# A change to a kernel

A Trainium2 kernel in raw Bass. Each change is traced through the code before it is run; then its result is given, and at the end why.

## The inputs

From the reference program:

~~~python
kernel_name = 'mk_audio_tower_d2_tok_audfeat1024_r4_3ebbc2'
~~~

The reference program's inputs, by name, type and shape:

~~~text
x: float32 [64, 375, 256]
L0_tok_conv_w: float32 [256, 256, 2]
L0_tok_conv_b: float32 [256]
L0_tok_ln_gamma: float32 [256]
L0_tok_ln_beta: float32 [256]
L0_attn_qkv_proj: float32 [768, 256]
L0_attn_qkv_bias: float32 [768]
L0_attn_out_proj: float32 [256, 256]
L0_attn_out_bias: float32 [256]
L0_ffn_w_gate: float32 [704, 256]
L0_ffn_w_up: float32 [704, 256]
L0_ffn_w_down: float32 [256, 704]
L1_attn_omega: float32 [64, 64]
L1_attn_wq: float32 [1024, 256]
L1_attn_wk: float32 [1024, 256]
L1_attn_wv: float32 [1024, 256]
L1_attn_wo: float32 [256, 1024]
L1_attn_bo: float32 [256]
L1_ffn_ln_gamma: float32 [256]
L1_ffn_ln_beta: float32 [256]
L1_ffn_fc1_q: int32 [256, 1024]
L1_ffn_fc1_scales: float32 [2, 1024]
L1_ffn_fc1_bias: float32 [1024]
L1_ffn_fc2_q: int32 [1024, 256]
L1_ffn_fc2_scales: float32 [8, 256]
L1_ffn_fc2_bias: float32 [256]
~~~

## The kernel

This version passes the check below. Parts that the changes do not touch are left out, as marked.

~~~python
import numpy as np
from contextlib import ExitStack
import concourse.bass as bass
from concourse import mybir
fp32 = mybir.dt.float32
fp32r = mybir.dt.float32r
int32 = mybir.dt.int32
ALU = mybir.AluOpType
ACT = mybir.ActivationFunctionType
AX = mybir.AxisListType
BATCH, SEQ, DM = 64, 375, 256
TOK = (SEQ + 1) // 2
EPS = 1e-5
KC = DM // 128
# ... lines 15 to 17 left out
F0 = 704
GW = F0 // 2
BLOCK = 16
F0C = [(c * 128, min(128, F0 - c * 128)) for c in range((F0 + 127) // 128)]
GROUPS = (F0 + 127) // 128
# ... lines 23 to 38 left out
NT = QT * 128
# ... lines 40 to 47 left out
def wait_for(eng, sem, count, last, per=1):
    if isinstance(count, int):
        count = min(count, last)
        if count <= 0:
            return
    eng.wait_ge(sem, count * per)
class Steps:
    def __init__(self, eng, sem, tile, per):
        self.eng, self.sem, self.base, self.n, self.per = eng, sem, tile * per, 0, per
    def add(self, instruction):
        instruction.then_inc(self.sem, 1)
        self.n += 1
    def wait(self):
        self.eng.wait_ge(self.sem, self.base + self.n)
# ... lines 62 to 64 left out
    def end(self):
        assert self.n == self.per, (self.n, self.per)
# ... lines 67 to 81 stand in the diff
                             small[:rows, k, :nb].unsqueeze(2).broadcast_to([rows, nb, BLOCK]), ALU.mult)
def fp4_round2(dve, st, v, m, out):
    st.add(dve.scalar_tensor_tensor(v, m, MAGIC, v, ALU.max, ALU.subtract))
    st.wait()
    st.add(dve.scalar_tensor_tensor(out, m, MAGIC, v, ALU.max, ALU.subtract))
# ... lines 87 to 102 left out
def row_bc(ap, rows):
    return ap.rearrange("(a n) -> a n", a=1).broadcast_to([rows, ap.shape[0]])
def layer0(nc, x, conv_w, conv_b, tok_g, tok_b, qkv_w, q_b, k_b, v_b, out_w, out_b, gate_w, up_w, down_w,
           h2_dram, ident, eps, exponent, w1, w1_loaded, wq, wk, wv, wo):
    with ExitStack() as ctx:
        def sb(name, shape, dt=fp32):
            return ctx.enter_context(nc.sbuf_tensor(name, shape, dt))
        def sem(name):
            return ctx.enter_context(nc.semaphore(name))
        conv_sb = sb("conv_sb", [128, 2 * KC, DM])
# ... lines 113 to 124 stand in the diff
        ln1 = sb("ln1", [128, DM])
        ln1T = sb("ln1T", [128, KC, 128])
# ... lines 127 to 137 left out
        ln2 = sb("ln2", [128, DM])
        xq = sb("xq", [128, DM])
        xqT = sb("xqT_hi", [128, KC, 128], fp32r), sb("xqT_lo", [128, KC, 128], fp32r)
# ... lines 141 to 147 stand in the diff
        binade_x, small_x = sb("binade_x", [128, DM]), sb("small_x", [128, 3, DM // BLOCK])
        stats, moments, rstd = sb("stats", [128, 3, 6]), sb("moments", [128, 3, 2]), sb("rstd", [128, 3, 1])
        nbias = sb("nbias", [128, 3, 1])
        psum = [ctx.enter_context(nc.psum_tensor(f"bank{i}", [128, 512], fp32)) for i in range(2)]
        tp, cv = psum
        sc = ctx.enter_context(nc.psum_tensor("sc", [128, 2, 512], fp32))
        pt = ctx.enter_context(nc.psum_tensor("pt", [128, 2, 512], fp32))
# ... lines 155 to 160 stand in the diff
        wraw = {"gate": sb("graw", [128, GROUPS, DM]), "up": sb("uraw", [128, GROUPS, DM]), "down": sb("draw", [128, KC, F0])}
        wflat = {n: t[:].rearrange("p j k -> p (j k)") for n, t in wraw.items()}
        width = {"gate": GROUPS * DM, "up": GROUPS * DM, "down": KC * F0}
        wsmall_t = {n: sb(f"{n}_small", [128, 3, width[n] // BLOCK]) for n in wraw}
# ... lines 165 to 176 stand in the diff
        def exists(t, lag):
            return not isinstance(t, int) or 0 <= t - lag < TILES
        def wait(eng, name, count, per=1):
            wait_for(eng, S[name], count, TILES, per)
        def wait_step(eng, name, tile, per, k):
            if isinstance(tile, int) and not 0 <= tile < TILES:
# ... lines 183 to 185 left out
        def bank_free(eng, t, prior, others):
            for name, tile, per, k in prior + (others if isinstance(t, int) else []):
                wait_step(eng, name, tile, per, k)
        def wait_stored(eng, name, t, par):
            if not isinstance(t, int) or t >= 0:
# ... lines 191 to 201 left out
                slot(t, t % 2)
        with nc.Block() as block:
# ... lines 204 to 210 stand in the diff
                    wait(sp, "h2_ready", w + 1)
                    for j in range(2):
                        dst = h2_dram[:, bass.ds(2 * w + j, 1), :].rearrange("b a d -> b (a d)")
                        sp.dma_start(dst, h2[par][64 * j:64 * j + 64, :]).then_inc(S[f"h2_stored{par}"], 16)
# ... lines 215 to 219 left out
                def weights(t):
                    if t == 0:
                        sp.dma_start(conv_sb[:], conv_w.rearrange("(c p) n -> p c n", p=128)).then_inc(wconv, 16)
                        load(0, 0)
                        for n, src in (("gate", gate_w), ("up", up_w)):
                            rows = 128 * (GROUPS - 1)
                            sp.dma_start(wraw[n][:, 0:GROUPS - 1, :], src[0:rows, :].rearrange("(j p) k -> p j k", p=128))\
                                .then_inc(W[n]["loaded"], 16)
                            sp.dma_start(wraw[n][0:LAST, GROUPS - 1, :], src[rows:F0, :]).then_inc(W[n]["loaded"], 16)
                            if n == "gate":
                                for dst, v in ((convb_bc, conv_b), (tokg_bc, tok_g), (tokb_bc, tok_b)):
                                    sp.dma_start(dst[:], row_bc(v, 128)).then_inc(wsmall, 16)
                                for dst, v in ((qb_col, q_b), (kb_col, k_b), (vb_col, v_b)):
                                    sp.dma_start(dst[:], v).then_inc(wsmall, 16)
                                for dst, v in ((q_sb, qkv_w[0]), (k_sb, qkv_w[1]), (v_sb, qkv_w[2])):
                                    sp.dma_start(dst[:], v.rearrange("(c p) n -> p c n", p=128)).then_inc(wqkv, 16)
                                sp.dma_start(outw_sb[:], out_w.rearrange("(c p) n -> p c n", p=128)).then_inc(wout, 16)
                                sp.dma_start(outb_bc[:], row_bc(out_b, 128)).then_inc(wout, 16)
                        sp.dma_start(wraw["down"][:], down_w.rearrange("(c p) k -> p c k", p=128)).then_inc(W["down"]["loaded"], 16)
                    if t == 5:
                        for dst, v in (("wq_sb", wq), ("wk_sb", wk), ("wv_sb", wv), ("wo_sb", wo)):
                            sp.dma_start(w1[dst][:], v.rearrange("(c p) n -> p c n", p=128)).then_inc(w1_loaded, 16)
                slots(sp, slot, weights)
                for par in range(2):
                    wait_stored(sp, "h2_stored", TILES - 2 + (TILES + par) % 2, par)
            @block.tensor
            def _(pe):
# ... lines 247 to 251 left out
                def v_product(t):
                    bank_free(pe, t, [("hh_step", t - 4, HH, HH)], [("vblk_ready", t - 2, 4, 4)])
# ... lines 254 to 258 left out
                                                 ln1T[:, c, 64 * n:64 * n + 64], v_sb[:, c, 128 * e:128 * (e + 1)],
                                                 start=c == 0, stop=c == KC - 1)
# ... lines 261 to 270 stand in the diff
                              [("attT_copied", t - 3, 1, 1), ("xqT_split", t - 4, 1, 1)])
                    wait(pe, "xq_ready", t - 2)
                    transposes(tp, [(128 * c, xq[:, 128 * c:128 * (c + 1)]) for c in range(KC)], "xq_transposed")
                def scores(t):
                    if isinstance(t, int) and t == 1:
                        pe.wait_ge(wfold, 6 + 2 * KC)
                    wait(pe, "qk_copied", t, QK)
                    wait(pe, "att_step", t - 1, ATT)
                    pe.sem_inc(S["scores_seen"], 1)
                    for c in range(KC):
                        for r in range(2):
                            for n in range(2):
                                p = slice(64 * r, 64 * r + 64)
# ... lines 284 to 291 left out
                def gate(t, r):
                    if isinstance(t, int) and t == 3 and r == 0:
                        pe.wait_ge(wlow, 8)
                    if r == 0:
                        bank_free(pe, t, [("qk_copied", t - 1, QK, QK)], [("hh_step", t - 4, HH, 3)])
# ... lines 297 to 300 left out
                def up(t, r):
                    if r == 0:
                        bank_free(pe, t, [("vblk_ready", t - 1, 4, 4)], [("hh_step", t - 4, HH, HH)])
# ... lines 304 to 306 left out
                def att_transpose(t):
                    bank_free(pe, t, [("xqT_split", t - 3, 1, 1)],
                              [("ln1T_copied", t - 1, 1, 1), ("attT_copied", t - 3, 1, 1)])
                    wait(pe, "att_step", t - 1, ATT)
                    av = att[:].rearrange("p h d -> p (h d)")
# ... lines 312 to 319 stand in the diff
                    last.then_inc(S["hq_transposed"], 1)
                def outproj(t):
                    bank_free(pe, t, [("y_step", t, YS, 1)], [("h2_ready", t - 5, 1, 1), ("h1_step", t - 3, H1S, 1)])
                    wait(pe, "attT_copied", t - 1)
                    for c in range(KC):
                        last = pe.matmul(cv[:, 0:DM], attT[:, c, :], outw_sb[:, c, :], start=c == 0, stop=c == KC - 1)
# ... lines 326 to 335 stand in the diff
                              [("xqT_split", t - 3, 1, 1), ("ln1T_copied", t - 1, 1, 1)])
                    wait(pe, "ln1_ready", t + 1)
                    transposes(tp, [(128 * c, ln1[:, 128 * c:128 * (c + 1)]) for c in range(KC)], "ln1_transposed")
# ... lines 339 to 345 stand in the diff
                                            P[:, 2 * i:2 * i + 2, :], ident[:])
                    last.then_inc(S["p_transposed"], 1)
                def qk_product(t):
                    if isinstance(t, int) and t == 0:
                        value_bias()
                        pe.wait_ge(wqkv, 16 * 3)
                    bank_free(pe, t, [("hh_step", t - 3, HH, 3)], [("qk_copied", t - 1, QK, QK)])
# ... lines 353 to 359 left out
                def pv_product(t, par):
                    wait(pe, "PT_copied", t)
# ... lines 362 to 409 left out
                def weight_rows(n, c, h):
                    for j in range(3 * h, 3 * h + 3):
                        rows = 128 if j < GROUPS - 1 else LAST
                        o = 128 * (j - 3 * h)
                        last = pe.transpose(pt[:, h, o:o + rows], wraw[n][0:rows, j, 128 * c:128 * (c + 1)],
                                            ident[0:rows, 0:rows])
                    last.then_inc(wtrans, 1)
# ... lines 417 to 423 stand in the diff
                    for c in range(KC):
                        last = pe.matmul(sc[:, 0, 0:DM], vb_wide[:, c, :], outw_sb[:, c, :], start=c == 0, stop=c == KC - 1)
                    last.then_inc(vbias, 1)
                def weight_jobs(n):
                    i = ("gate", "up").index(n)
                    pe.wait_ge(W[n]["ready"], 1)
                    pe.wait_ge(S["PT_copied"], 1)
                    for k in range(2 * KC):
                        if 4 * i + k >= 2:
                            pe.wait_ge(wlow, 4 * i + k - 1)
                        weight_rows(n, k // 2, k % 2)
                def down_jobs():
                    pe.wait_ge(W["down"]["ready"], 1)
                    pe.wait_ge(S["PT_copied"], 3)
# ... lines 438 to 444 stand in the diff
                        last.then_inc(wtrans, 1)
                slots(pe, slot, weights)
            @block.scalar
            def _(act):
                def copy(dst, src, done):
                    act.activation(dst, src, ACT.Copy).then_inc(S[done], 1)
# ... lines 451 to 464 left out
                def h1_copy(t, par):
                    wait_step(act, "h1_step", t - 3, H1S, 1)
                    wait(act, "h2_ready", t - 4)
                    copy(h1b[par][:], h1[par][:], "h1b_ready")
                def v_copy(t, par):
                    wait(act, "v_done", t)
                    wait(act, "pv_done", t - 2)
                    for e in range(2):
                        p = slice(64 * e, 64 * e + 64)
                        for n in range(2):
                            c = e * (D0 + 1)
                            copy(vblk[par][p, :, n, c:c + D0],
# ... lines 477 to 484 left out
                def att_copy(t):
                    wait(act, "att_transposed", t - 1)
                    wait(act, "outproj_done", t - 2)
                    copy(attT[:], tp[:, 0:256], "attT_copied")
                def exponentials(t):
                    wait(act, "shift_step", t, SHIFT)
                    act.activation(P[:], P[:], ACT.Exp, scale=SCALE0).then_inc(S["probs_ready"], 1)
# ... lines 492 to 499 stand in the diff
                    copy(ln1T[:], tp[:, 0:256], "ln1T_copied")
                    if isinstance(t, int) and t == 0:
                        weight_magnitude("gate")
                def probs_copy(t):
                    wait(act, "p_transposed", t)
                    wait(act, "pv_done", t - 1)
                    copy(PT[:].rearrange("p i t -> p (i t)"), pt[:].rearrange("p a b -> p (a b)"), "PT_copied")
                def xq_magnitude(t):
                    wait_step(act, "xq_step", t - 2, XQ, XM)
                    magnitude(binade_x[:], ln2[:], "xabs_ready")
                def hq_magnitude(t):
                    wait(act, "hv_ready", t - 2)
                    wait(act, "hqb_step", t - 3, ROUND2_OPS)
                    magnitude(binade[:], hh[:], "habs_ready")
                def xq_copy(t):
                    wait(act, "xq_transposed", t - 2)
                    wait(act, "up_done", t - 3, 2)
                    copy(xqT[0][:], tp[:, 0:256].rearrange("p (c t) -> p c t", c=KC), "xqT_copied")
                def normalize(dst, src, k, done):
                    act.activation(dst, src, ACT.Identity, bias=nbias[:, k, :], scale=rstd[:, k, :]).then_inc(S[done], 1)
                def ln0_normalize(t):
                    wait(act, "rs0", t + 1, 4)
                    wait(act, "gb_step", t, 3)
                    wait(act, "ln1_ready", t)
                    normalize(h0[:], y0[:], 0, "ln0")
                def ln1_normalize(t):
                    wait(act, "rs1", t + 1, 4)
                    wait(act, "ln1_transposed", t)
                    normalize(ln1[:], h0[:], 1, "ln1_ready")
                def ln2_normalize(t, par):
# ... lines 530 to 540 stand in the diff
                        down_copy()
                    if exists(t, 3):
# ... lines 543 to 553 left out
                    if isinstance(t, int) and t == 2:
                        weight_high("up")
                    if exists(t, 0):
# ... lines 557 to 572 stand in the diff
                    if isinstance(t, int) and t == 0:
                        weight_magnitude("up")
                    if isinstance(t, int) and t == 2:
                        weight_magnitude("down")
                def weight_magnitude(n):
                    act.wait_ge(W[n]["scaled"], 1)
# ... lines 579 to 584 stand in the diff
                    return slice(384 * h, min(F0, 384 * (h + 1)))
                def weight_high(n):
                    i = ("gate", "up").index(n)
                    for k in range(2 * KC):
# ... lines 589 to 591 left out
                        copy_weight((gate_w0, up_w0)[i][0][:, c, w], pt[:, h, 0:w.stop - w.start])
                def down_copy():
                    for c in range(KC):
                        k = slice(128 * c, 128 * (c + 1))
                        for h in range(2):
# ... lines 597 to 604 stand in the diff
            @block.vector
            def _(dve):
                def row_statistics(st, k, src):
                    st.wait()
                    st.add(dve.bn_stats(stats[:, k, :], src))
                def row_moments(st, k):
                    st.wait_alone(S["stats_seen"])
                    st.add(dve.bn_aggr(moments[:, k, :], stats[:, k, :]))
                    st.end()
                def hq_round(z):
                    wait(dve, "habs_ready", z + 1)
                    wait(dve, "hq_transposed", z)
                    st = Steps(dve, S["hqb_step"], z, ROUND2_OPS)
                    fp4_round2(dve, st, hh[:], binade[:], hq[:])
                    st.end()
                def conv_read(t):
                    wait(dve, "conv_done", t + 1)
                    wait(dve, "ln0", t)
                    st = Steps(dve, S["y_step"], t, YS)
# ... lines 624 to 638 left out
                def glu_gate(z, r):
                    wait_step(dve, "tanh_done", z, 2, r + 1)
                    if r == 0:
                        wait(dve, "hqb_step", z, ROUND2_OPS)
# ... lines 643 to 649 left out
                def hq_scales(z):
                    wait(dve, "hq_ready", z)
                    wait(dve, "hh_step", z + 1, HH)
                    st = Steps(dve, S["hqa_step"], z, SCALE_OPS)
                    fp4_scales(dve, st, hh[:], small, 128, F0, gain=2.0)
                    st.end()
                def h1_add(y, par):
                    wait(dve, "outproj_done", y + 1)
                    wait(dve, "gb_step", y + 1, 3)
                    wait(dve, "h1b_ready", y - 1)
                    st = Steps(dve, S["h1_step"], y, H1S)
                    st.add(dve.tensor_tensor(h1[par][:], cv[:, 0:DM], h0b[par][:], ALU.add))
                    return st
                def h2_add(w, par):
                    wait(dve, "down_done", w + 1)
# ... lines 665 to 676 stand in the diff
                def xq_round(y, st):
                    wait(dve, "xabs_ready", y + 1)
                    wait(dve, "xq_transposed", y)
                    fp4_round2(dve, st, ln2[:], binade_x[:], xq[:])
                    st.end()
                def att_divide(y):
# ... lines 683 to 686 left out
                    st.add(dve.reciprocal(rden[:], o[:, :, D0]))
                    st.wait()
                    st.add(dve.tensor_tensor(att[:], o[:, :, 0:D0], rden[:].unsqueeze(2).broadcast_to([128, H0, D0]),
                                             ALU.mult))
                    st.end()
                def xq_low(t):
# ... lines 693 to 698 stand in the diff
                    n_st.add(dve.bn_stats(stats[:, 1, :], h0[:]))
                    return n_st
                def slot(t, par):
# ... lines 702 to 705 left out
                        xq_low(t)
                    if exists(t, 0):
# ... lines 708 to 723 stand in the diff
                        dve.wait_ge(vbias, 1)
                        dve.tensor_tensor(outb_bc[:], outb_bc[:], sc[:, 0, 0:DM], ALU.add).then_inc(wfold, 1)
                        weight_scales("up", 2)
                        weight_round("gate")
                    if isinstance(t, int) and t == 1:
                        dve.wait_ge(S["rs1"], 4 * 2)
# ... lines 730 to 734 left out
                    if isinstance(t, int) and t == 2:
                        weight_low("up")
                    if exists(t, 3):
                        glu_gate(t - 3, 1)
# ... lines 739 to 748 stand in the diff
                        att_divide(t - 1)
                    if isinstance(t, int) and t == 2:
# ... lines 751 to 753 left out
                def weight_scales(n, pieces):
# ... lines 755 to 757 left out
                    fp4_scales(dve, st, wflat[n], wsmall_t[n], 128, width[n])
                    st.end()
                def weight_round(n):
                    dve.wait_ge(W[n]["abs"], 1)
                    st = Steps(dve, W[n]["round"], 0, ROUND2_OPS)
                    fp4_round2(dve, st, wflat[n], wmag[n][:], wflat[n])
                    st.end()
                def weights(t):
                    if t == 0:
                        for n in ("gate", "up"):
                            dve.memset(wraw[n][LAST:128, GROUPS - 1, :], 0.0).then_inc(wpad, 1)
# ... lines 769 to 775 left out
                        dve.wait_ge(wconv, 16)
                        for kk in range(2):
# ... lines 778 to 783 stand in the diff
                        dve.tensor_tensor(rowmask[:], eighths[:, 0:4], eighths[:, 4:8], ALU.add).then_inc(wfold, 1)
                        dve.wait_ge(wfold, 5 + KC)
                        for c in range(KC):
                            dve.tensor_scalar(kb_masked[:, c, :], rowmask[:], kb_col[:, c:c + 1], None, ALU.mult)\
                                .then_inc(wfold, 1)
                        weight_scales("gate", 2)
                def weight_low(n):
                    i = ("gate", "up").index(n)
                    for k in range(2 * KC):
                        c, h = k // 2, k % 2
                        dve.wait_ge(whigh, 4 * i + k + 1)
                        w = split(h)
                        hi, lo = (x[:, c, w] for x in (gate_w0, up_w0)[i])
# ... lines 797 to 802 stand in the diff
                def rsqrt(t, k):
                    name = f"rs{k}"
                    pool.tensor_tensor(rstd[:, k, :], moments[:, k, 1:2], eps[:, 0:1], ALU.add).then_inc(S[name], 1)
                    pool.tensor_scalar(nbias[:, k, :], moments[:, k, 0:1], -1.0, None, ALU.mult).then_inc(S[name], 1)
                    pool.wait_ge(S[name], 4 * t + 1)
# ... lines 808 to 821 stand in the diff
                        wait(pool, "ln0", t + 1)
# ... lines 823 to 828 stand in the diff
                        weight_scaled("gate")
                        weight_scaled("up")
                    if isinstance(t, int) and t == 1:
# ... lines 832 to 836 left out
                    if exists(t, 3):
                        wait(pool, "hqa_step", t - 2, SCALE_OPS)
                        fp4_scaled(pool, hh[:], hh[:], small, 2, 128, F0).then_inc(S["hv_ready"], 1)
                    if exists(t, 2):
                        wait(pool, "xq_step", t - 1, XQ)
                        fp4_scaled(pool, xq[:], xq[:], small_x, 1, 128, DM).then_inc(S["xq_ready"], 1)
                def weight_scaled(n):
                    pool.wait_ge(W[n]["scales"], SCALE_OPS)
                    fp4_scaled(pool, wflat[n], wflat[n], wsmall_t[n], 2, 128, width[n]).then_inc(W[n]["scaled"], 1)
                def weight_values(n):
                    pool.wait_ge(W[n]["round"], ROUND2_OPS)
                    fp4_scaled(pool, wflat[n], wflat[n], wsmall_t[n], 1, 128, width[n]).then_inc(W[n]["ready"], 1)
                def weights(t):
                    if t == 0:
# ... lines 851 to 860 left out
                                           pattern=[[-D0, 8]], channel_multiplier=1).then_inc(wconst, 1)
# ... lines 862 to 867 stand in the diff
                        pool.wait_ge(wfold, 6 + 2 * KC)
# ... lines 869 to 871 left out
def product3(pe, out, lhs, rhs, start, stop):
    pe.matmul(out, lhs[0], rhs[1], start=start, stop=False)
    pe.matmul(out, lhs[1], rhs[0], start=False, stop=False)
    return pe.matmul(out, lhs[0], rhs[0], start=False, stop=stop)
def layer1(nc, omega, bo, ln_g, ln_b, fc1_q, fc1_s, fc1_b, fc2_q, fc2_s, fc2_b, h2_dram, out, ident, eps, exponent,
           w1, w1_memory, w1_loaded):
    GCH = SLOTS * CH
    with ExitStack() as ctx:
        def sb(name, shape, dt=fp32):
            return ctx.enter_context(nc.sbuf_tensor(name, shape, dt))
        def split(name, shape):
            return sb(name + "_hi", shape, fp32r), sb(name + "_lo", shape, fp32r)
        def sem(name):
            return ctx.enter_context(nc.semaphore(name))
# ... lines 886 to 896 left out
        cload, cconst, cstep, csplit = sem("cload"), sem("cconst"), sem("cstep"), sem("csplit")
        czero = sem("czero")
        q1_loaded, q2_loaded, s2_loaded = sem("q1_loaded"), sem("q2_loaded"), sem("s2_loaded")
        with ExitStack() as tmp:
# ... lines 901 to 905 left out
            with nc.Block() as block:
                @block.sync
                def _(sp):
                    sp.dma_start(q1[:], fc1_q.rearrange("(c p) n -> p c n", p=GROUP)).then_inc(q1_loaded, 16)
                    sp.dma_start(q2[:], fc2_q.rearrange("(c p) n -> p c n", p=GROUP)).then_inc(q2_loaded, 16)
                    sp.dma_start(w2[:].rearrange("p c n -> p (c n)"),
                                 row_bc(fc2_s.rearrange("c n -> (c n)"), 128)).then_inc(s2_loaded, 16)
                    for dst, src in ((bo_bc, bo), (lng_bc, ln_g), (lnb_bc, ln_b), (fc2b_bc, fc2_b)):
                        sp.dma_start(dst[:], row_bc(src, 128)).then_inc(cload, 16)
                    sp.dma_start(fc1b[:], fc1_b).then_inc(cload, 16)
                    sp.dma_start(fc1s[:], fc1_s).then_inc(cload, 16)
                    sp.wait_ge(cconst, 1)
                    for h in range(2):
                        p = slice(64 * h, 64 * h + 64)
                        sp.dma_start(omega2[p, p], omega).then_inc(cload, 16)
# ... lines 921 to 944 left out
                def _(act):
                    def high(dst, src):
                        act.activation(dst, src, ACT.Copy).then_inc(csplit, 1)
# ... lines 948 to 957 left out
                def _(dve):
                    def low(dst, src, hi, n):
                        dve.wait_ge(csplit, n)
                        dve.tensor_tensor(dst[:], src, hi[:].bitcast(fp32), ALU.subtract).then_inc(cstep, 1)
# ... lines 962 to 970 left out
                    dve.tensor_scalar(fc1_w[:], q1[:], -128.0, None, ALU.add).then_inc(cstep, 1)
# ... lines 972 to 975 left out
                    dve.scalar_tensor_tensor(w2[:], q2[:], -128.0, w2[:], ALU.add, ALU.mult).then_inc(cstep, 1)
# ... lines 977 to 987 left out
        xT, hT = split("xT1", [128, KC, NT]), split("hT", [128, KC, NT])
# ... lines 989 to 1002 left out
        S = {n: sem(n) for n in (
# ... lines 1004 to 1013 left out
        def wait(eng, name, slot_count, per=1):
            wait_for(eng, S[name], slot_count, SLOTS, per)
# ... lines 1016 to 1040 left out
        def run_place(table, s, c, n, par, lag=0):
# ... lines 1042 to 1049 left out
        with nc.Block() as block:
            @block.sync
            def _(sp):
                def step(s, c, par):
                    if c == 1 and has_slot(s + 1):
                        wait(sp, "xn_ready", s + 1, QT)
                        wait(sp, "h3_start", s + 1)
# ... lines 1057 to 1062 left out
                    if c == 2 and has_slot(s - 3):
                        wait(sp, "out_ready", s - 2, 8)
# ... lines 1065 to 1071 left out
                for par in range(2):
                    sp.wait_ge(S[f"out_stored{par}"], 48 * ((SLOTS + 1 - par) // 2))
            @block.tensor
            def _(pe):
                read = [[], []]
                def bank_free(i):
                    for name, count in read[i]:
                        pe.wait_ge(S[name], count)
                    read[i].clear()
                def c1_qk(s, c, g):
                    if c == 0:
                        wait(pe, "xT_lo", s + 1, KC)
# ... lines 1084 to 1099 left out
                def c3_scores(g, b):
# ... lines 1101 to 1103 left out
                    pe.sem_inc(S["scores_seen"], 1)
# ... lines 1105 to 1224 left out
            def _(act):
                def copy(dst, src, done):
                    act.activation(dst, src, ACT.Copy).then_inc(S[done], 1)
# ... lines 1228 to 1298 left out
            def _(dve):
                def low(dst, src, hi, done):
                    dve.tensor_tensor(dst, src, hi.bitcast(fp32), ALU.subtract).then_inc(S[done], 1)
# ... lines 1302 to 1330 left out
                def xn_transpose(s):
                    for k in range(KC):
                        dve.wait_ge(S["xT_hi"], s * 2 + (k + 1))
# ... lines 1334 to 1338 left out
                def add_rows(s, j, dst, ready, added):
                    if j > 0:
                        dve.wait_ge(S[added], s * 8 + 2 * j)
                    for i, q in enumerate((slice(0, 2), slice(2, 3))):
                        dve.wait_ge(S[ready], s * 8 + (2 * j + (i + 1)))
                        d = dst[:, q, :].rearrange("p q d -> p (q d)")
                        dve.tensor_tensor(d, A_flat[:, DM * q.start:DM * q.stop], d, ALU.add).then_inc(S[added], 1)
# ... lines 1346 to 1353 left out
                def fc1(s, f):
                    dve.wait_ge(S["fc1_done"], s * (2 * FC) + (2 * f + 2))
                    dve.wait_ge(S[f"pre_step{f % 2}"], s * 8 + (2 * (f // 2) + 1))
                    dve.scalar_tensor_tensor(pre[f % 2][:], A[:, 1, 0:NT], fc1s[:, FC + f:FC + f + 1], pre[f % 2][:],
                                             ALU.mult, ALU.add).then_inc(S[f"pre_step{f % 2}"], 1)
                def fc1_y(s, f):
                    dve.wait_ge(S["tanh_done"], s * FC + (f + 1))
                    y = tanh_y[f % 2][:]
                    dve.scalar_tensor_tensor(y, y, 1.0, pre[f % 2][:], ALU.add, ALU.mult).then_inc(S["y_ready"], 1)
                def statistics(s, k, src, name):
# ... lines 1364 to 1366 left out
                    st.wait_alone(S["stats_seen"])
# ... lines 1368 to 1370 left out
                def normalize(s, k, dst, src, name):
                    for q in range(QT):
                        dve.tensor_scalar(dst[:, q, :], src[:, q, :], moments[:, k, q, 0:1], rstd[:, k, q:q + 1],
                                          ALU.subtract, ALU.mult).then_inc(S[name], 1)
# ... lines 1375 to 1414 left out
            def _(pool):
                def rsqrt(s, k, name):
                    pool.tensor_tensor(rstd[:, k, :], moments[:, k, :, 1], eps[:, 0:QT], ALU.add).then_inc(S[name], 1)
# ... lines 1418 to 1421 left out
                def fc1_lo(s, f):
                    pool.wait_ge(S["y_hi"], s * FC + (f + 1))
                    pool.tensor_tensor(yT[1][:, f % RING, :], tanh_y[f % 2][:], yT[0][:, f % RING, :].bitcast(fp32),
                                       ALU.subtract).then_inc(S["y_lo"], 1)
                def slot_work(s, c, par):
                    if c == 0 and has_slot(s - 2):
# ... lines 1428 to 1430 left out
                        pool.tensor_tensor(x4[:], x4[:], bc(lnb_bc), ALU.add).then_inc(S["h5_gb"], 1)
                    if c == 1 and has_slot(s):
# ... lines 1433 to 1435 left out
                        pool.tensor_tensor(h3[par][:], hx[:], bc(bo_bc), ALU.add).then_inc(S["h3_start"], 1)
                    if c == 2 and has_slot(s - 2):
                        r = res[par]
                        pool.wait_ge(S["res_step"], (s - 2) * 2 + 1)
                        pool.tensor_tensor(r[:], r[:], bc(fc2b_bc), ALU.add).then_inc(S["res_step"], 1)
# ... lines 1441 to 1448 left out
                    if c == 7 and has_slot(s - 1):
# ... lines 1450 to 1455 left out
                        pool.tensor_tensor(r[:], h3[1 - par][:], x4[:], ALU.add).then_inc(S["res_step"], 1)
                def step(s, c, par):
# ... lines 1458 to 1460 left out
                    if has_chunk(g):
                        wait_g(pool, "sq_hi", g + 1)
                        pool.tensor_tensor(sqs[1][:], sq[:], sqs[0][:].bitcast(fp32), ALU.subtract).then_inc(S["sq_lo"], 1)
# ... lines 1464 to 1506 left out
~~~

## The check

Each version is built for the chip and then run in the instruction-level simulator with its race detector on. The run must end, and the outputs must be finite and agree with the reference within bounds. A version can fail by a data race, a semaphore race, a deadlock, NaN or inf, wrong values, a read of memory that it has not written, or a refusal by the build. The simulator fills memory that was never written with NaN and refuses most reads of bytes that still belong to an earlier tile.

## Change 1, to the kernel above

~~~diff
--- before.py
+++ after.py
@@ -67,15 +67,19 @@
 def blocks(ap):
     return ap.rearrange("p (b k) -> p b k", k=BLOCK)
 SCALE_OPS, ROUND2_OPS = 4, 2
-def fp4_scales(dve, st, x, small, rows, width, gain=1.0):
+def fp4_amax(dve, st, x, small, rows, width):
+    st.add(dve.tensor_reduce(small[:rows, 0, :width // BLOCK], blocks(x), AX.X, ALU.max, apply_absolute_value=True))
+def fp4_inverse(dve, st, small, rows, width, gain=1.0):
     amax, scale, inv = (small[:rows, k, :width // BLOCK] for k in range(3))
-    st.add(dve.tensor_reduce(amax, blocks(x), AX.X, ALU.max, apply_absolute_value=True))
     st.wait()
     st.add(dve.tensor_scalar(scale, amax, 1.0 / (6.0 * gain), 1e-12, ALU.mult, ALU.max))
     st.wait()
     st.add(dve.tensor_scalar(inv, scale, gain * NUDGE, None, ALU.mult))
     st.wait()
     st.add(dve.reciprocal(inv, inv))
+def fp4_scales(dve, st, x, small, rows, width, gain=1.0):
+    fp4_amax(dve, st, x, small, rows, width)
+    fp4_inverse(dve, st, small, rows, width, gain)
 def fp4_scaled(eng, out, x, small, k, rows, width):
     nb = width // BLOCK
     return eng.tensor_tensor(blocks(out), blocks(x),
@@ -113,12 +117,14 @@
         q_sb, k_sb, v_sb = (sb(n, [128, KC, DM]) for n in ("q_sb", "k_sb", "v_sb"))
         outw_sb = sb("outw_sb", [128, KC, DM])
         gate_w0, up_w0 = (tuple(sb(f"{n}_{p}", [128, KC, F0], fp32r) for p in ("hi", "lo")) for n in ("gate", "up"))
-        down_sb = sb("down_sb", [128, len(F0C), DM])
+        down_w0 = tuple(sb(f"down_{p}", [128, len(F0C), DM], fp32r) for p in ("hi", "lo"))
         convb_bc, tokg_bc, tokb_bc, outb_bc = (sb(n, [128, DM]) for n in ("convb_bc", "tokg_bc", "tokb_bc", "outb_bc"))
         qb_col, kb_col, vb_col = (sb(n, [128, KC]) for n in ("qb_col", "kb_col", "vb_col"))
         vb_wide = sb("vb_wide", [128, KC, 128])
         eighths, rowmask, kb_masked = sb("eighths", [128, 8]), sb("rowmask", [128, 4]), sb("kb_masked", [128, KC, 4])
+        conv_w0 = tuple(sb(f"conv_{p}", [128, 2 * KC, DM], fp32r) for p in ("hi", "lo"))
         xT = [sb(f"xT{i}", [128, 2 * KC, 128]) for i in range(2)]
+        xTs = sb("xT_hi", [128, 2 * KC, 128], fp32r), sb("xT_lo", [128, 2 * KC, 128], fp32r)
         y0 = sb("y0", [128, DM])
         h0 = sb("h0", [128, DM])
         h0b = [sb(f"h0b{i}", [128, DM]) for i in range(2)]
@@ -141,7 +147,7 @@
         tanh_g = sb("tanh_g", [128, GW])
         hh = sb("hh", [128, F0])
         hq = sb("hq", [128, F0])
-        hqT = sb("hqT", [128, len(F0C), 128])
+        hqT = tuple(sb(f"hqT_{p}", [128, len(F0C), 128], fp32r) for p in ("hi", "lo"))
         h2 = [sb(f"h2_{i}", [128, DM]) for i in range(2)]
         binade = sb("binade", [128, F0])
         small = sb("small", [128, 3, 128])
@@ -155,6 +161,7 @@
         gu = ctx.enter_context(nc.psum_tensor("gu", [128, 2, 512], fp32))
         wconv, wsmall, wqkv, wout = sem("wconv"), sem("wsmall"), sem("wqkv"), sem("wout")
         wconst, vones, wfold, vbias = sem("wconst"), sem("vones"), sem("wfold"), sem("vbias")
+        wconv_hi, wconv_lo = sem("wconv_hi"), sem("wconv_lo")
         wpad, wtrans, whigh, wlow, wdown = sem("wpad"), sem("wtrans"), sem("whigh"), sem("wlow"), sem("wdown")
         W = {n: {k: sem(f"{n}_{k}") for k in ("loaded", "scales", "scaled", "abs", "round", "ready")}
              for n in ("gate", "up", "down")}
@@ -165,12 +172,12 @@
         wmag = {n: sb(f"{n}_mag", [128, width[n]]) for n in wraw}
         LAST = F0 - 128 * (GROUPS - 1)
         S = {n: sem(n) for n in (
-            "stats_seen", "scores_seen", "rs0", "rs1", "rs2", "x_loaded0", "x_loaded1", "conv_done", "y_step", "ln0", "gb_step", "st1",
+            "stats_seen", "scores_seen", "rs0", "rs1", "rs2", "x_loaded0", "x_loaded1", "x_high", "x_low", "conv_done", "y_step", "ln0", "gb_step", "st1",
             "ln1_ready", "ln1_transposed", "ln1T_copied", "qk_done", "v_done", "qk_copied", "vblk_ready",
             "scores_done", "shift_step", "probs_ready", "p_transposed", "PT_copied", "pv_done", "att_step",
             "att_transposed", "attT_copied", "outproj_done", "h1_step", "h1b_ready", "ln2_ready", "xq_step", "xabs_ready", "xq_ready",
             "xq_transposed", "xqT_copied", "xqT_split", "gate_done", "up_done", "tanh_done", "hh_step", "hqa_step", "hv_ready", "habs_ready", "hqb_step",
-            "hq_ready", "hq_transposed", "hqT_copied", "down_done", "h2_ready", "h2_stored0", "h2_stored1")}
+            "hq_ready", "hq_transposed", "hqT_copied", "hqT_split", "down_done", "h2_ready", "h2_stored0", "h2_stored1")}
         QK, YS, H1S, ST1, HH, SHIFT, ATT = KC + 4 * KC, 3, 3, 2, 4, 2, 2
         XM = SCALE_OPS + 1
         XQ = XM + ROUND2_OPS
@@ -204,7 +211,7 @@
             @block.sync
             def _(sp):
                 def load(t, par):
-                    wait(sp, "conv_done", t - 1)
+                    wait(sp, "x_low", t - 1)
                     sp.dma_start(xT[par][:].rearrange("p c t -> p (c t)"), x[bass.ds(t * 128, 128), :])\
                         .then_inc(S[f"x_loaded{par}"], 16)
                 def store(w, par):
@@ -261,10 +268,10 @@
                     last.then_inc(S["v_done"], 1)
                 def conv(t, par):
                     bank_free(pe, t, [("h2_ready", t - 5, 1, 1)], [("h1_step", t - 3, H1S, 1), ("y_step", t - 1, YS, 1)])
-                    pe.wait_ge(S[f"x_loaded{par}"], t * 8 + (16 - 8 * par))
+                    wait(pe, "x_low", t + 1)
                     for c in range(2 * KC):
-                        last = pe.matmul(cv[:, 0:DM], xT[par][:, c, :], conv_sb[:, c, :], start=c == 0,
-                                         stop=c == 2 * KC - 1)
+                        last = product3(pe, cv[:, 0:DM], [x[:, c, :] for x in xTs], [w[:, c, :] for w in conv_w0],
+                                        c == 0, c == 2 * KC - 1)
                     last.then_inc(S["conv_done"], 1)
                 def xq_transpose(t):
                     bank_free(pe, t, [("ln1T_copied", t - 1, 1, 1)],
@@ -312,8 +319,8 @@
                     transposes(tp, [(128 * c, av[:, 128 * c:128 * (c + 1)]) for c in range(KC)], "att_transposed")
                 def hq_transpose(t):
                     if isinstance(t, int) and t == 4:
-                        pe.wait_ge(wdown, 6)
-                    bank_free(pe, t, [("PT_copied", t - 2, 1, 1)], [("hqT_copied", t - 5, 2, 2)])
+                        pe.wait_ge(wlow, 8 + 6)
+                    bank_free(pe, t, [("PT_copied", t - 2, 1, 1)], [("hqT_split", t - 5, 2, 2)])
                     wait(pe, "hq_ready", t - 3)
                     for f, (o, w) in enumerate(F0C):
                         last = pe.transpose(pt[0:w, f // 4, 128 * (f % 4):128 * (f % 4 + 1)], hq[:, o:o + w], ident[:])
@@ -326,10 +333,10 @@
                     last.then_inc(S["outproj_done"], 1)
                 def down(t):
                     bank_free(pe, t, [("h1_step", t - 2, H1S, 1)], [("y_step", t, YS, 1), ("h2_ready", t - 5, 1, 1)])
-                    wait(pe, "hqT_copied", t - 3, 2)
+                    wait(pe, "hqT_split", t - 3, 2)
                     for f, (o, w) in enumerate(F0C):
-                        last = pe.matmul(cv[:, 0:DM], hqT[0:w, f, :], down_sb[0:w, f, :], start=f == 0,
-                                         stop=f == len(F0C) - 1)
+                        last = product3(pe, cv[:, 0:DM], [x[0:w, f, :] for x in hqT], [x[0:w, f, :] for x in down_w0],
+                                        f == 0, f == len(F0C) - 1)
                     last.then_inc(S["down_done"], 1)
                 def ln1_transpose(t):
                     bank_free(pe, t, [("attT_copied", t - 2, 1, 1)],
@@ -339,7 +346,7 @@
                 def p_transpose(t):
                     if isinstance(t, int) and t == 2:
                         pe.wait_ge(wlow, 8)
-                    bank_free(pe, t, [("hqT_copied", t - 4, 2, 2)], [("PT_copied", t - 2, 1, 1)])
+                    bank_free(pe, t, [("hqT_split", t - 4, 2, 2)], [("PT_copied", t - 2, 1, 1)])
                     wait(pe, "probs_ready", t)
                     for i in range(PAIRS):
                         last = pe.transpose(pt[:, i // 4, 128 * (i % 4):128 * (i % 4 + 1)],
@@ -417,7 +424,7 @@
                 def weights(t):
                     if t == 0:
                         pe.wait_ge(vones, 8)
-                        pe.wait_ge(wfold, 4)
+                        pe.wait_ge(wconv_lo, 1)
                 def value_bias():
                     pe.wait_ge(wfold, 4 + KC)
                     pe.wait_ge(wout, 32)
@@ -438,7 +445,7 @@
                     for k in range(2 * KC):
                         c, h = k // 2, k % 2
                         if k >= 2:
-                            pe.wait_ge(wdown, 2 * c - 1 if h == 0 else 3 * c)
+                            pe.wait_ge(wlow, 8 + (2 * c - 1 if h == 0 else 3 * c))
                         for f, (b, w) in list(enumerate(F0C))[3 * h:3 * h + 3]:
                             last = pe.transpose(pt[0:w, h, 128 * (f - 3 * h):128 * (f - 3 * h + 1)],
                                                 wraw["down"][:, c, b:b + w], ident[:])
@@ -492,8 +499,9 @@
                 def hq_copy(t):
                     wait(act, "hq_transposed", t - 3)
                     wait(act, "down_done", t - 4)
-                    copy(hqT[:, 0:5, :], pt[:].rearrange("p a b -> p (a b)")[:, 0:640], "hqT_copied")
-                    copy(hqT[0:64, 5, :], pt[0:64, 1, 128:256], "hqT_copied")
+                    copy(hqT[0][:, 0:5, :], pt[:].rearrange("p a b -> p (a b)")[:, 0:640].rearrange("p (f t) -> p f t", t=128),
+                         "hqT_copied")
+                    copy(hqT[0][0:64, 5, :], pt[0:64, 1, 128:256], "hqT_copied")
                 def ln1_copy(t):
                     wait(act, "ln1_transposed", t + 1)
                     wait(act, "v_done", t)
@@ -530,11 +538,19 @@
                     wait(act, "rs2", t - 1, 4)
                     wait(act, "xq_step", t - 2, XQ)
                     normalize(ln2[:], h1[par][:], 2, "ln2_ready")
+                def x_copy(t, par):
+                    act.wait_ge(S[f"x_loaded{par}"], t * 8 + (16 - 8 * par))
+                    wait(act, "conv_done", t)
+                    copy(xTs[0][:], xT[par][:], "x_high")
                 def slot(t, par):
                     if exists(t, 3):
                         xq_copy(t)
                     if exists(t, 1):
                         v_copy(t, 1 - par)
+                    if exists(t, 3):
+                        h1_copy(t, 1 - par)
+                    if exists(t, -1):
+                        x_copy(t + 1, 1 - par)
                     if isinstance(t, int) and t == 2:
                         weight_high("gate")
                     if isinstance(t, int) and t == 4:
@@ -557,16 +573,14 @@
                         ln1_normalize(t)
                     if exists(t, 2):
                         ln2_normalize(t, par)
-                    if exists(t, 3):
-                        h1_copy(t, 1 - par)
                     if exists(t, 0):
                         ln1_copy(t)
                     if exists(t, 1):
                         probs_copy(t)
+                    if exists(t, 3):
+                        hq_magnitude(t)
                     if exists(t, 2):
                         xq_magnitude(t)
-                    if exists(t, 3):
-                        hq_magnitude(t)
                     if exists(t, 0):
                         k_copy(t)
                         q_copy(t)
@@ -579,6 +593,9 @@
                     act.activation(wmag[n][:], wflat[n], ACT.Abs, scale=SLOPE).then_inc(W[n]["abs"], 1)
                 def weights(t):
                     if t == 0:
+                        x_copy(0, 0)
+                        act.wait_ge(wfold, 4)
+                        act.activation(conv_w0[0][:], conv_sb[:], ACT.Copy).then_inc(wconv_hi, 1)
                         act.wait_ge(wsmall, 16 * 6)
                         act.wait_ge(wfold, 5 + 2 * KC)
                 def split(h):
@@ -597,8 +614,8 @@
                             act.wait_ge(wtrans, 8 + 2 * c + h + 1)
                             o = pt[:, h, 0:384].rearrange("p (f k) -> p f k", k=128)
                             n = 3 - h
-                            act.activation(down_sb[:, 3 * h:3 * h + n, k], o[:, 0:n, :], ACT.Copy).then_inc(wdown, 1)
-                        act.activation(down_sb[0:LAST, 5, k], o[0:LAST, 2, :], ACT.Copy).then_inc(wdown, 1)
+                            act.activation(down_w0[0][:, 3 * h:3 * h + n, k], o[:, 0:n, :], ACT.Copy).then_inc(wdown, 1)
+                        act.activation(down_w0[0][0:LAST, 5, k], o[0:LAST, 2, :], ACT.Copy).then_inc(wdown, 1)
                 def copy_weight(dst, src):
                     act.activation(dst, src, ACT.Copy).then_inc(whigh, 1)
                 slots(act, slot, weights)
@@ -665,12 +682,14 @@
                     wait(dve, "h1b_ready", w + 1)
                     wait_stored(dve, "h2_stored", w - 2, par)
                     dve.tensor_tensor(h2[par][:], cv[:, 0:DM], h1b[par][:], ALU.add).then_inc(S["h2_ready"], 1)
-                def xq_scales(y):
+                def xq_amax(y):
                     wait(dve, "xq_ready", y)
                     wait(dve, "ln2_ready", y + 1)
                     st = Steps(dve, S["xq_step"], y, XQ)
-                    fp4_scales(dve, st, ln2[:], small_x, 128, DM)
+                    fp4_amax(dve, st, ln2[:], small_x, 128, DM)
                     return st
+                def xq_scales(st):
+                    fp4_inverse(dve, st, small_x, 128, DM)
                 def xq_scaled(st):
                     st.wait()
                     st.add(fp4_scaled(dve, ln2[:], ln2[:], small_x, 2, 128, DM))
@@ -693,6 +712,13 @@
                     wait(dve, "xqT_copied", t - 2)
                     dve.tensor_tensor(xqT[1][:], tp[:, 0:256].rearrange("p (c t) -> p c t", c=KC), xqT[0][:].bitcast(fp32),
                                       ALU.subtract).then_inc(S["xqT_split"], 1)
+                def hq_low(t):
+                    wait(dve, "hqT_copied", t - 3, 2)
+                    dve.tensor_tensor(hqT[1][:, 0:5, :],
+                                      pt[:].rearrange("p a b -> p (a b)")[:, 0:640].rearrange("p (f t) -> p f t", t=128),
+                                      hqT[0][:, 0:5, :].bitcast(fp32), ALU.subtract).then_inc(S["hqT_split"], 1)
+                    dve.tensor_tensor(hqT[1][0:64, 5, :], pt[0:64, 1, 128:256], hqT[0][0:64, 5, :].bitcast(fp32),
+                                      ALU.subtract).then_inc(S["hqT_split"], 1)
                 def ln0_statistics(t):
                     n_st = Steps(dve, S["st1"], t, ST1)
                     wait_step(dve, "gb_step", t, 3, 2)
@@ -708,16 +734,21 @@
                         row_moments(y_st, 0)
                     if isinstance(t, int) and t == 2:
                         weight_low("gate")
+                    if isinstance(t, int) and t == 4:
+                        down_low()
                     if exists(t, 1):
                         s_st = score_max(t - 1)
                         score_shift(t - 1, s_st)
                     if exists(t, 3):
                         glu_gate(t - 3, 0)
                         glu_up(t - 3, 0)
+                    if exists(t, 4):
+                        hq_low(t)
+                    if exists(t, 0):
+                        n_st = ln0_statistics(t)
                     if exists(t, 2):
                         h_st = h1_add(t - 2, par)
                     if exists(t, 0):
-                        n_st = ln0_statistics(t)
                         row_moments(n_st, 1)
                     if isinstance(t, int) and t == 0:
                         dve.wait_ge(wout, 32)
@@ -739,10 +770,12 @@
                         glu_up(t - 3, 1)
                         hq_scales(t - 3)
                     if exists(t, 2):
-                        x_st = xq_scales(t - 2)
-                        xq_scaled(x_st)
+                        x_st = xq_amax(t - 2)
                     if exists(t, 4):
                         h2_add(t - 4, par)
+                    if exists(t, 2):
+                        xq_scales(x_st)
+                        xq_scaled(x_st)
                     if exists(t, 2):
                         xq_round(t - 2, x_st)
                     if exists(t, 1):
@@ -778,6 +811,10 @@
                             for c in range(KC):
                                 w = conv_sb[:, kk * KC + c, c * 128:(c + 1) * 128]
                                 dve.scalar_tensor_tensor(w, ident[:], 0.5, w, ALU.mult, ALU.add).then_inc(wfold, 1)
+                        dve.wait_ge(wfold, 4)
+                        dve.wait_ge(wconv_hi, 1)
+                        dve.tensor_tensor(conv_w0[1][:], conv_sb[:], conv_w0[0][:].bitcast(fp32), ALU.subtract)\
+                            .then_inc(wconv_lo, 1)
                         dve.wait_ge(wsmall, 16 * 6)
                         for c in range(KC):
                             dve.tensor_copy(vb_wide[:, c, :], vb_col[:, c:c + 1].broadcast_to([128, 128])).then_inc(wfold, 1)
@@ -797,6 +834,14 @@
                         dve.tensor_tensor(lo, pt[:, h, 0:w.stop - w.start], hi.bitcast(fp32), ALU.subtract).then_inc(wlow, 1)
                 def split(h):
                     return slice(384 * h, min(F0, 384 * (h + 1)))
+                def down_low():
+                    for c in range(KC):
+                        k = slice(128 * c, 128 * (c + 1))
+                        for h, p, g, count in ((0, 128, slice(0, 3), 1), (1, 128, slice(3, 5), 2), (1, LAST, slice(5, 6), 3)):
+                            dve.wait_ge(wdown, 3 * c + count)
+                            hi, lo = (x[0:p, g, k] for x in down_w0)
+                            o = pt[0:p, h, 0:384].rearrange("p (f k) -> p f k", k=128)[:, g.start - 3 * h:g.stop - 3 * h, :]
+                            dve.tensor_tensor(lo, o, hi.bitcast(fp32), ALU.subtract).then_inc(wlow, 1)
                 slots(dve, slot, weights)
             @block.gpsimd
             def _(pool):
@@ -808,14 +853,18 @@
                     pool.tensor_tensor(rstd[:, k, :], rstd[:, k, :], exponent[:, 0:1], ALU.pow).then_inc(S[name], 1)
                     pool.wait_ge(S[name], 4 * t + 3)
                     pool.tensor_tensor(nbias[:, k, :], nbias[:, k, :], rstd[:, k, :], ALU.mult).then_inc(S[name], 1)
+                def x_low(t, par):
+                    wait(pool, "x_high", t + 1)
+                    pool.tensor_tensor(xTs[1][:], xT[par][:], xTs[0][:].bitcast(fp32), ALU.subtract)\
+                        .then_inc(S["x_low"], 1)
                 def slot(t, par):
+                    if exists(t, 4):
+                        wait(pool, "hqb_step", t - 3, ROUND2_OPS)
+                        fp4_scaled(pool, hq[:], hq[:], small, 1, 128, F0).then_inc(S["hq_ready"], 1)
                     if exists(t, 1):
                         pool.wait_ge(S["gb_step"], 3 * (t - 1) + 2)
                         wait_step(pool, "h1_step", t - 3, H1S, 1)
                         pool.tensor_tensor(h0b[1 - par][:], h0[:], outb_bc[:], ALU.add).then_inc(S["gb_step"], 1)
-                    if exists(t, 4):
-                        wait(pool, "hqb_step", t - 3, ROUND2_OPS)
-                        fp4_scaled(pool, hq[:], hq[:], small, 1, 128, F0).then_inc(S["hq_ready"], 1)
                     if exists(t, 0):
                         wait(pool, "y_step", t + 1, YS)
                         rsqrt(t, 0)
@@ -823,6 +872,9 @@
                         pool.tensor_tensor(h0[:], h0[:], tokg_bc[:], ALU.mult).then_inc(S["gb_step"], 1)
                         pool.wait_ge(S["gb_step"], 3 * t + 1)
                         pool.tensor_tensor(h0[:], h0[:], tokb_bc[:], ALU.add).then_inc(S["gb_step"], 1)
+                    if exists(t, -1):
+                        x_low(t + 1, 1 - par)
+                    if exists(t, 0):
                         wait(pool, "st1", t + 1, ST1)
                         rsqrt(t, 1)
                     if isinstance(t, int) and t == 0:
@@ -862,6 +914,7 @@
                         pool.wait_ge(wconst, 8)
                         pool.affine_select(out=eighths[:], in_=eighths[:], compare_op=ALU.is_ge, fill=0.0,
                                            base=D0 - 1, pattern=[[D0, 8]], channel_multiplier=-1).then_inc(wconst, 1)
+                        x_low(0, 0)
                         pool.wait_ge(wsmall, 16 * 6)
                     if t == 1:
                         weight_values("gate")
~~~

### Trace

1. Hunks in order.
- `fp4_scales` splits into `fp4_amax` and `fp4_inverse`.
- `down_sb` becomes the fp32r pair `down_w0`; new fp32r pairs `conv_w0`, `xTs`.
- `hqT` becomes an fp32r pair.
- New semaphores `wconv_hi`, `wconv_lo`, `x_high`, `x_low`, `hqT_split`.
- SP `load` waits on `x_low`.
- PE `conv` and `down` use `product3` into `cv`; `hq_transpose`, `p_transpose`, `down_jobs` wait on `hqT_split` and `wlow`; `weights` waits on `wconv_lo`.
- ACT: `hq_copy`, `down_copy` write high halves; new `x_copy`; `h1_copy` moves early; `hq_magnitude` precedes `xq_magnitude`; high copy of `conv_sb`.
- DVE: `xq_scales` splits; new `hq_low`, `down_low`, low part of `conv_sb`; `ln0_statistics` precedes `h1_add`; `h2_add` follows `xq_amax`.
- POOL: new `x_low`; the `hq` scaling moves first.

2. `fp4` split. Four `st.add` and three `st.wait()` remain in the old order, so `SCALE_OPS` = 4 and `XQ` = 7 hold. `h2_add` between them increments `h2_ready`, not `xq_step`; the first `st.wait()` in `fp4_inverse` still covers `amax`.

3. SBUF growth per partition: `down_w0` 12288 against 6144, `conv_w0` 8192, `xTs` 4096, `hqT` 6144 against 3072: 21504 bytes more. Allocations at lines 127-137 and 886-896 are left out, so no total can be formed. Five semaphores are added.

4. The x chain. `x_copy(0,0)` waits `x_loaded0` ≥ 16; `x_copy(1,1)` waits 8+8 = 16; tile 2 waits `x_loaded0` ≥ 32. Each is a whole count for one parity.
- Is `xTs[0]` overwritten under a reader? `x_copy(t)` waits `conv_done` ≥ t. `conv(t-1)` waited `x_low` ≥ t, so POOL's read is also complete.
- Is `xTs[1]` overwritten under `conv(t-1)`? `x_low(t)` waits `x_high` ≥ t+1, and that copy followed `conv_done` ≥ t.
- Is `xT[par]` reloaded early? `load(t)` waits `x_low` ≥ t-1: tile t-2's subtraction, which followed its ACT copy.
- Last trip: `exists(t,-1)` stops at t+1 = TILES-1, giving TILES increments; `conv(TILES-1)` waits for TILES. In a dynamic loop `exists` is true for every t; that loop's range is left out.
- The SP slot body is left out. Tile t+1 must be loaded during slot t; `load(t+1)` needs only `x_low` ≥ t, issued in POOL slot t-1, and `load(0, 0)` stands in `weights(0)`.

5. Conv weights. ACT waits `wfold` ≥ 4: the four diagonal updates (kk 0..1, c 0..1) are the first increments printed; lines 769-775 are left out. DVE waits `wfold` ≥ 4 and `wconv_hi` ≥ 1, then writes `conv_w0[1]`. PE waits `wconv_lo` ≥ 1, which covers both halves. POOL's `x_low(0,0)` waits on ACT's first instruction, which needs only the load. No cycle forms.

6. Legality. `hq_low` and `down_low` each take one PSUM input and one SBUF input, all starting at partition 0. The Trainium skill, "PSUM — Partial Sum Buffer", allows VectorE one PSUM tensor input. POOL's `x_low` touches SBUF only, and its inputs come from ACT and DMA through `x_high`. Shapes in `down_low`: g = 0:3 gives `o[:,0:3]`; g = 3:5 gives 0:2; g = 5:6 gives 2:3 on 64 rows. `LAST` = 704-640 = 64. `down` reads `[0:64, 5, :]` for f = 5, exactly the written rows. In `product3` only the first matmul of c = 0 has `start`, so one group fills `cv[:, 0:256]`.

7. `down_jobs` against `down_low`. `wlow` has 8 from gate and up; `down_low` adds 9..14, after waits on `wdown` 1..6.
- k = 2 writes bank 0 after `wlow` ≥ 8+1 = 9: DVE read bank 0 for c = 0, after ACT's copy.
- k = 3 writes bank 1 after `wlow` ≥ 8+3 = 11: both bank-1 readers.
- `hq_transpose(4)` waits 14, all of them.
- ACT against DVE on one bank: DVE's count-2 read of `pt[:,1,0:256]` waits `wdown` ≥ 2 only, while ACT's third copy reads `pt[0:64,1,256:384]`. No wait separates them. The same skill page reports that two engines reading one bank and quadrant together collide on the chip. The bytes are disjoint and both are reads. Whether the race detector counts this pair, the Trainium skill does not say. This stays open.
- `down_low` sits early in DVE slot 4 and `down_copy` early in ACT slot 4. ACT's earlier waits there: `x_copy(5)` needs `conv_done` ≥ 5. DVE's `conv_read(4)` needs the same count. The PE position of `down_jobs` is left out; its copies by ACT already followed `xq_copy(4)` and `v_copy(4)`. A cycle needs `conv(4)` behind k ≥ 2 of `down_jobs`, which the printed lines do not show.

8. `hqT` and `pt`. `hq_low(t)` waits `hqT_copied` ≥ 2(t-3), both copies, so ACT is off `pt`. At t = 4 that is 2. `hqT[1]` is rewritten after `hq_copy(t)`, which waited `down_done` ≥ t-4. `down(t)` waits `hqT_split` ≥ 2(t-3). `p_transpose(t)` waits for tile t-4, both steps, before writing `pt`. `hq_transpose(t)` waits `PT_copied` of tile t-2, which followed `p_transpose(t-1)` and so `hq_low(t-1)`. Both halves and both banks are covered.

9. Placement of `hq_low(t)`. It needs `hq_transpose(t)`, which needs `hq_ready` ≥ t-3 from POOL's first instruction of slot t. That waits `hqb_step` ≥ 2(t-3), the rounding of tile t-4. The call of `hq_round` is left out. `glu_gate(t-3, 0)` waits for the same count and precedes `hq_low`, so the rounding was already issued. PE instructions ahead of `hq_transpose` must not need `ln0_statistics(t)` or `h1_add(t-2)`; `down`, `ln1_transpose` and `p_transpose` are defined after it, but the call order is left out.

10. `ln0_statistics` before `h1_add`. It waits `gb_step` ≥ 3t+2, from POOL after `ln0` ≥ t+1. POOL's earlier wait, `h1_step` of tile t-3, came from DVE slot t-1. POOL's `x_low(t+1)` follows the increment. `stats[:,1,:]` is read by `row_moments` after `wait_alone`.

11. `h1_copy` early. At t = 5 it waits `h1_step` tile 2 (DVE slot 4) and `h2_ready` ≥ 1 (`h2_add(0)`, slot 4); both precede. It reads `h1` of tile t-3; `h1_add(t-1)` rewrites that buffer after `h1b_ready` ≥ t-2, this very copy. `h2_add(t-3)` reads `h1b` after the same count.

12. Magnitude swap. `hq_magnitude(t)` waits `hv_ready` ≥ t-2, from POOL after `hq_scales(t-3)`, which DVE issues before `xq_amax`. `xq_round` waits for `xq_magnitude`, now behind it, and nothing in that chain needs `xq_round`. `h2_add(t-4)` needs `down(t)`, which needs `hq_low(t)` and `h1_add(t-2)`, both earlier on DVE.

13. POOL reorder. The `hq` scaling reads `small[:,1]`; `hq_scales(t-3)` rewrites `small` after `hq_ready` ≥ t-3. `hq_round` rewrites `hq` after `hq_transposed`. The `h0b` addition keeps its own waits.

14. Values. High plus low in three products drops only the low-by-low term, far below the quantisation steps downstream; some fp4 roundings may flip.

15. Weighing. No fault is certain from the printed lines. First among possible ones is the unordered ACT and DVE read of bank 1 in step 7; next, a cycle through the unseen PE order; then SBUF space. The riskiest closed access is PE rewriting `pt` under `hq_low`, closed by `("hqT_split", t - 4, 2, 2)` in `p_transpose`. The forecast is a pass.

Verdict before the run: it passes the check (chance of passing: 66 in 100).

### Result

The version failed with a data race.

~~~text
PsumBankConflict: PSUM bank conflict (core 0): DVE READ(pt) and the earlier Activation READ(pt) both use PSUM bank 5, partitions 0-31, and nothing orders them: the earlier instruction is Activation instruction #108 and engine DVE is only synchronized with Activation instructions through #107.
Prior Instruction I-2433 : ACT Activation out=[dt.float32r@down_hi_set+1280:[[1536, 64], [1, 128]]] in=[dt.float32@pt_set+768:[[1024, 64], [1, 128]], 0, 1, 0] func=ActivationFunctionType.Copy  update:S[wdown]++1
Current Instruction I-3348 : DVE TensorTensor wait:S[wdown]>=2 out=[dt.float32r@down_lo_set+768:[[1536, 128], [256, 2], [1, 128]]] in=[dt.float32@pt_set+512:[[1024, 128], [1, 256]], dt.float32@down_hi_set+768:[[1536, 128], [256, 2], [1, 128]]] op=AluOpType.subtract  update:S[wlow]++1
~~~

## Trying a fix

Step 7 left this pair open. I-2433 is ACT's third copy, `pt_set+768` on 64 partitions; I-3348 is DVE's read at `pt_set+512`, held only by `wdown>=2`. Both use bank 5. The repair must make that DVE wait count the third copy too, for each `c`.

~~~diff
--- before.py
+++ after.py
@@ -838,5 +838,5 @@
                     for c in range(KC):
                         k = slice(128 * c, 128 * (c + 1))
-                        for h, p, g, count in ((0, 128, slice(0, 3), 1), (1, 128, slice(3, 5), 2), (1, LAST, slice(5, 6), 3)):
+                        for h, p, g, count in ((0, 128, slice(0, 3), 1), (1, 128, slice(3, 5), 3), (1, LAST, slice(5, 6), 3)):
                             dve.wait_ge(wdown, 3 * c + count)
                             hi, lo = (x[0:p, g, k] for x in down_w0)
~~~

DVE's first bank-1 read now waits for `wdown` 3 or 6, after both ACT reads of that bank. ACT's third copy needs no `wlow` beyond what its transposes needed, and PE's k = 3 waits for `wlow` 11, reached with `c` = 0 finished, so no cycle forms. Bank 0 is already ordered. The remaining risk is a later fault that this one hid, such as another bank conflict or a cycle through the unprinted PE order. Chance of passing: 84 in 100.

The patched version passed the check.

The run confirms the count: with DVE's wait at `wdown` 3 and 6 the conflict is gone, and neither the later fault nor the cycle that the forecast allowed for appeared. The patched version was not run on a chip. The patch cures the fault with real ordering. It gives up only the overlap of DVE's `slice(3, 5)` subtraction with ACT's third copy. The one edit serves both values of `c`; no other place to mend shows.

## Why change 1 failed

The deciding rule is in the message and in the Trainium skill, "PSUM — Partial Sum Buffer": two engines must not access one bank and quadrant at once, even as two reads of disjoint columns.

Before the change ACT alone read these transposes, and its copies were in order on one engine.

By that page an overlap harms a chip too: it raises `PSUM_COLLISION` with status 1004, and colliding readers mostly get wrong data (not run for this kernel).

The trace in hindsight. Step 7 found the pair, then closed with "This stays open." It assumed that disjoint bytes and two reads might be excused. The page it cited reports collisions for reads against reads on disjoint columns, and the message shows that the race detector counts such a pair.

Step 15 said "No fault is certain from the printed lines". The missing order rests on two printed counts and on no left-out line, so the forecast should have been a failure by a data race.

Step 4 misplaces one increment: `x_low` ≥ t comes from tile t-1, issued in POOL slot t-2, not t-1. Its conclusion stands.

The other two suspects, a PE-order cycle and SBUF space, did not arise in the patched version, which differs in one count only.

To carry over. When a change adds a second engine as reader of a PSUM tensor, check that each of the other engine's accesses to that bank and quadrant is ordered before or after the new read, not only the copy whose output it consumes. An unordered pair of reads by two engines in one bank and quadrant is a fault even on disjoint columns, not an open question.
